# A change to a kernel

A Trainium2 kernel in raw Bass. Each change is traced through the code before it is run; then its result is given, and at the end why.

## The inputs

From the reference program:

~~~python
kernel_name = 'mk_conv_preact_d2_conv_nchw32_r4_d6d470'
~~~

The reference program's inputs, by name, type and shape:

~~~text
x: float32 [8, 32, 64, 64]
L0_conv_W_ih_f: float32 [64, 32]
L0_conv_W_hh_f: float32 [64, 16]
L0_conv_b_ih_f: float32 [64]
L0_conv_b_hh_f: float32 [64]
L0_conv_W_ih_b: float32 [64, 32]
L0_conv_W_hh_b: float32 [64, 16]
L0_conv_b_ih_b: float32 [64]
L0_conv_b_hh_b: float32 [64]
L0_conv_W_lin: float32 [32, 32]
L0_conv_b_lin: float32 [32]
L1_conv_conv_w: float32 [32, 32, 3, 3]
L1_conv_conv_b: float32 [32]
L1_conv_offx_dw_w: float32 [32, 1, 3, 3]
L1_conv_offx_dw_b: float32 [32]
L1_conv_offx_bn_g: float32 [32]
L1_conv_offx_bn_b: float32 [32]
L1_conv_offx_pw_w: float32 [9, 32, 1, 1]
L1_conv_offx_pw_b: float32 [9]
L1_conv_offy_dw_w: float32 [32, 1, 3, 3]
L1_conv_offy_dw_b: float32 [32]
L1_conv_offy_bn_g: float32 [32]
L1_conv_offy_bn_b: float32 [32]
L1_conv_offy_pw_w: float32 [9, 32, 1, 1]
L1_conv_offy_pw_b: float32 [9]
L1_conv_dscx_w: float32 [32, 32, 9]
L1_conv_dscy_w: float32 [32, 32, 9]
L1_conv_fus_w: float32 [32, 96, 1, 1]
L1_conv_fus_bn_g: float32 [32]
L1_conv_fus_bn_b: float32 [32]
~~~

## The kernel

This version passes the check below. Parts that the changes do not touch are left out, as marked.

~~~python
import concourse.bass as bass
from concourse import mybir
from contextlib import ExitStack
F32 = mybir.dt.float32
BF16 = mybir.dt.bfloat16
P = 128
Q = 4
C = 32
S = 64
PIX = S * S
L = 2 * PIX
HID = 16
K = 9
SEQ = 2 * S
DQ = Q * HID
ROWS = 8
CH = ROWS * S
NCH = L // CH
PAD = S + 2
PARTS = 3
NOFF = Q * K
ONE_ROW = PARTS * NOFF
NROW = ONE_ROW + 2
HROWS = ROWS // 2
SL = HROWS * S
NSEL = Q * 4 + 2
GN_EPS = 1e-5
BN_EPS = 1e-5
GN1, GN2, BNX, BNY, BNF = range(5)
(V_BLIN, V_CONVB, V_FG, V_FB, V_G1, V_G2) = range(6)
V_DWB, V_BNG, V_BNB, V_PWB = 6, 8, 10, 12
V_DW = 14
NVEC = V_DW + 18
def build(nc, x, wx, whh, wlin, gate_bias, gate_ind, cw, fus, dsc, pw, dm, vec, avg, sel, pos, out):
    ACT = mybir.ActivationFunctionType
    ALU = mybir.AluOpType
    AX = mybir.AxisListType
    ds = bass.ds
    ctx = ExitStack()
    with ctx:
        def sb(name, shape, dt=F32):
            return ctx.enter_context(nc.sbuf_tensor(name, shape, dt))
        def sem(name):
            return ctx.enter_context(nc.semaphore(name))
# ... lines 45 to 61 left out
        psum = ctx.enter_context(nc.psum_tensor("psum", [P, 8 * CH], F32))
        ps = [psum[:, i * CH:(i + 1) * CH] for i in range(8)]
        xv = xs[:, :].rearrange("p (b f t) -> p b f t", b=2, f=S)
        xg = img[:, 0:L].rearrange("p (b f t) -> p b f t", b=2, f=S)
        pad = img[:, :].rearrange("p (b h w) -> p b h w", b=2, h=PAD)
        acc = seq[:, 0:L]
        hall = seq[:, 0:L].rearrange("p (f b t) -> p f b t", f=S, b=2)
        accv = acc.rearrange("p (b h w) -> p b h w", b=2, h=S)
        o = 0
        def region(n):
            nonlocal o
            o += n
            return wide[:, o - n:o]
        wx_s = region(2 * 4 * DQ).rearrange("p (d g m) -> p d g m", d=2, g=4)
        whh_s = region(4 * P).rearrange("p (g m) -> p g m", g=4)
        wlin_s = region(P)
        gb_f = region(2 * P)[0:12, :].rearrange("p (a m) -> p a m", a=2)
        gb_r = region(P)[0:12, :]
        gb_1 = region(P // 2)[0:12, :].bitcast(BF16)
        gb_2 = region(P // 2)[0:12, :].bitcast(BF16)
        gb_b = region(P // 2)[0:12, :].bitcast(BF16)
        gi_b = region(2 * S)[0:12, :].bitcast(BF16)
        gc = region(2 * 2 * S).rearrange("p (b n) -> p b n", b=2)
        sifo = region(2 * 3 * S).rearrange("p (b n) -> p b n", b=2)
        prod = region(2 * 2 * S).rearrange("p (b n) -> p b n", b=2)
        tc_ = region(2 * S).rearrange("p (b n) -> p b n", b=2)
        hst = region(2 * 2 * S).rearrange("p (s b n) -> p s b n", s=2, b=2)
        xst = region(2 * 2 * 2 * S).rearrange("p (s d b n) -> p s d b n", s=2, d=2, b=2)
        dsc_s = region(2 * K * P)[0:C, :].rearrange("p (a k m) -> p a k m", a=2, k=K)
        f23_s = region(3 * C)[0:C, :].rearrange("p (a m) -> p a m", a=3)
        assert o <= 2 * L
        h_x = wide[:, 0:L]
        h_y = wide[:, L:2 * L]
        hxv = h_x.rearrange("p (b h w) -> p b h w", b=2, h=S)
        hyv = h_y.rearrange("p (b h w) -> p b h w", b=2, h=S)
        hv = (hxv, hyv)
        o = 0
        vt = region(2 * 4 * Q * SL).rearrange("p (a k q n) -> p a k q n", a=2, k=4, q=Q)
        v8 = region(2 * 2 * SL).rearrange("p (a q n) -> p a q n", a=2, q=2)
        yt = region(2 * Q * HROWS * P).rearrange("p (a q r m) -> p a q r m", a=2, q=Q, r=HROWS)
        xc = region(2 * SL).rearrange("p (a n) -> p a n", a=2)
        wm = region(2 * Q * K * C).rearrange("p (a q n) -> p a q n", a=2, q=Q)
        assert o <= 2 * L
        fin = h_y
# ... lines 106 to 110 left out
        ob = [offs[:, a * L:(a + 1) * L] for a in range(2)]
        x_in = sem("x_in"); lstm_in = sem("lstm_in"); conv_in = sem("conv_in"); misc_in = sem("misc_in")
        pos_in = sem("pos_in"); dmask_in = sem("dmask_in"); act_turn = sem("act_turn"); stored = sem("stored")
        mean_in = sem("mean_in"); mean_out = sem("mean_out"); dev_in = sem("dev_in")
        var_out = sem("var_out"); sqrt_in = sem("sqrt_in"); sqrt_out = sem("sqrt_out")
        norm_done = sem("norm_done"); link = sem("link")
        xg_ready = sem("xg_ready"); gb_ready = sem("gb_ready")
        gates_ready = [sem(f"gates_ready{b}") for b in range(2)]
        sig_ready = [sem(f"sig_ready{b}") for b in range(2)]
        prod_ready = [sem(f"prod_ready{b}") for b in range(2)]
        c_ready = [sem(f"c_ready{b}") for b in range(2)]
        tc_ready = [sem(f"tc_ready{b}") for b in range(2)]
        h_ready = [sem(f"h_ready{b}") for b in range(2)]
        xst_ready = sem("xst_ready"); x_used = sem("x_used"); h_stored = sem("h_stored"); hf_stored = sem("hf_stored"); pool_turn = sem("pool_turn")
        lin_ready = sem("lin_ready"); x1_ready = sem("x1_ready")
        fuse_mm = sem("fuse_mm"); zeroed = sem("zeroed"); fuse_ev = sem("fuse_ev"); pool_chain = sem("pool_chain")
        pad_zero = sem("pad_zero"); pad_ready = sem("pad_ready");
        conv_mm = sem("conv_mm"); conv_ev = sem("conv_ev")
        dw_done = sem("dw_done"); relu_done = sem("relu_done")
        off_mm = sem("off_mm"); part1 = sem("part1"); rest1 = sem("rest1")
        part2 = sem("part2"); rest2 = sem("rest2"); part3 = sem("part3"); rows_set = sem("rows_set")
        wm_zero = sem("wm_zero"); wm_ready = sem("wm_ready"); y8_zero = sem("y8_zero")
        xc_ready = sem("xc_ready"); d_ready = sem("d_ready"); d_read = sem("d_read"); v_ready = sem("v_ready")
        y_ready = sem("y_ready"); y_read = sem("y_read"); y8_ready = sem("y8_ready"); y8_read = sem("y8_read")
        out_ready = sem("out_ready"); out_read = sem("out_read"); fin_relu = sem("fin_relu"); fin_ready = sem("fin_ready")
        def pad_rows(b, row, dy, dx, n):
            return pad[:, b, ds(row + dy, n), dx:dx + S]
        UNROLL = 8
        HATS = 9
        def hat_tile(par, i):
            return v8[:, par, :, :] if i == 8 else vt[:, par, i // 2, 2 * (i % 2):2 * (i % 2) + 2, :]
        HAT_STEP = (0, 1, 3, 4, 6, 7, 9, 10, 12)
        D_BANK, Y_BANK, Y8_BANK, O_BANK = (0, 1, 2), (3, 4), 5, (6, 7)
        ND = 3
        NORM_BANK = 7
        CONV_SPLIT = 2
        block = ctx.enter_context(nc.Block())
        @block.sync
        def _(sp):
            for q in range(Q):
                for b in range(2):
                    sp.dma_start(xv[C * q:C * q + C, b], x[2 * q + b]).then_inc(x_in, 16)
            sp.dma_start(wx_s, wx).then_inc(lstm_in, 16)
            sp.dma_start(whh_s, whh).then_inc(lstm_in, 16)
            sp.dma_start(wlin_s, wlin).then_inc(lstm_in, 16)
            sp.wait_ge(lin_ready, NCH)
# ... lines 157 to 167 left out
            sp.wait_ge(stored, 16 * 8 * Q)
        @block.gpsimd
        def _(pool):
            chain = [0]
            def step(ins):
                chain[0] += 1
                ins.then_inc(pool_chain, 1)
                pool.wait_ge(pool_chain, chain[0])
            nc.gpsimd.memset(y8[:, :, :, :, :], 0.0).then_inc(y8_zero, 1)
            nc.gpsimd.memset(gc, 0.0)
            nc.gpsimd.memset(hst, 0.0).then_inc(zeroed, 1)
            nc.gpsimd.nop().then_inc(h_stored, 2)
            def stage_x(f, fb, par):
                nc.gpsimd.tensor_copy(xst[:, par, 0], xg[:, :, f, :])
                nc.gpsimd.tensor_copy(xst[:, par, 1], xg[:, :, fb, :]).then_inc(xst_ready, 1)
            def store_h(f, fb, par, count, staged):
                for b in range(2):
                    pool.wait_ge(h_ready[b], count)
                pool.wait_ge(xst_ready, staged)
                pool.sem_inc(pool_turn, 1)
                nc.gpsimd.tensor_copy(hall[0:DQ, f], hst[0:DQ, par]).then_inc(hf_stored, 1)
                pool.wait_ge(hf_stored, count - 1)
                pool.sem_inc(pool_turn, 1)
                nc.gpsimd.tensor_copy(hall[DQ:P, fb], hst[DQ:P, par]).then_inc(h_stored, 1)
            pool.wait_ge(xg_ready, 2)
            for st in range(2):
                stage_x(st, S - 1 - st, st)
            with pool.Fori(0, S // 2 - 1) as it:
                for par in range(2):
                    pool.wait_ge(x_used, it * 2 + (par + 1))
                    pool.wait_ge(h_stored, it * 2 + (par + 2))
                    pool.sem_inc(pool_turn, 1)
                    stage_x(ds(it * 2 + (par + 2), 1), ds(it * -2 + (S - 3 - par), 1), par)
                    store_h(ds(it * 2 + par, 1), ds(it * -2 + (S - 1 - par), 1), par, it * 2 + (par + 2),
                            it * 2 + (par + 3))
            for st in range(S - 2, S):
                store_h(st, S - 1 - st, st % 2, st + 2, S)
                pool.wait_ge(h_stored, 2 + st + 1)
            pool.wait_ge(x_used, S)
            nc.gpsimd.memset(pad[:, :, 0:PAD:PAD - 1, :], 0.0).then_inc(pad_zero, 1)
            nc.gpsimd.memset(pad[:, :, 1:1 + S, 0:PAD:PAD - 1], 0.0).then_inc(pad_zero, 1)
            pool.wait_ge(part3, 2 + NCH)
            step(nc.gpsimd.memset(wm, 0.0))
            for a in range(2):
                for q in range(Q):
                    s_ = slice(C * q, C * q + C)
                    w3 = wc[s_, a, :].rearrange("p (k o) -> p k o", k=K)
                    nc.gpsimd.tensor_copy(wm[s_, a, q, 0:P].rearrange("p (k o) -> p k o", k=4), w3[:, 0:8:2, :])
                    nc.gpsimd.tensor_copy(wm[s_, a, q, P:2 * P].rearrange("p (k o) -> p k o", k=4), w3[:, 1:8:2, :])
                    last = nc.gpsimd.tensor_copy(wm[s_, a, q, 2 * P:2 * P + C], w3[:, 8, :])
            last.then_inc(wm_ready, 1)
            pool.wait_ge(wm_ready, 1)
            def chunk(a, b, r, g, fresh):
                for par in range(2):
                    if not fresh:
                        pool.wait_ge(y8_ready, r * 2 + (2 * g + par - 1))
                    r4 = ds(r * ROWS + (1 + HROWS * par), HROWS)
                    src = pad[:, b, r4, 1:1 + S] if a == 0 else pad[:, b, 1:1 + S, r4].rearrange("p h w -> p w h")
                    nc.gpsimd.tensor_copy(xc[:, par, :].rearrange("p (r n) -> p r n", r=HROWS), src).then_inc(xc_ready, 1)
            for a in range(2):
                for b in range(2):
                    g0 = a * NCH + b * 8
                    if g0 == 0:
                        chunk(a, b, 0, 0, True)
                    with pool.Fori(1 if g0 == 0 else 0, 8) as r:
                        chunk(a, b, r, g0, False)
        @block.scalar
        def _(act):
            act.dma_start(vecs[:, :], vec).then_inc(misc_in, 16)
            act.dma_start(avgs[:, :, :], avg).then_inc(misc_in, 16)
            act.dma_start(gb_f, gate_bias).then_inc(lstm_in, 16)
            act.dma_start(gi_b, gate_ind.bitcast(BF16)).then_inc(lstm_in, 16)
            act.dma_start(dsc_s, dsc).then_inc(conv_in, 16)
            act.dma_start(f23_s[:, 0:3, :], fus[1]).then_inc(conv_in, 16)
# ... lines 242 to 245 left out
            for a in range(2):
                act.wait_ge(fuse_mm, a + 1)
                nc.scalar.activation(wc[:, a, :], ps[a][:, 0:K * C], ACT.Copy, scale=-1.0).then_inc(fuse_ev, 1)
            act.wait_ge(fuse_mm, 3)
            for n in range(3):
                m = min(4, K - 4 * n) * P
                last = nc.scalar.activation(of[:, K * P + 4 * P * n:K * P + 4 * P * n + m], ps[2 + n][:, 0:m], ACT.Copy)
            nc.scalar.activation(cbias, ps[5][:, 0:1], ACT.Copy).then_inc(fuse_ev, 1)
            def norm_sqrt(i, n):
                act.wait_ge(sqrt_in, i + 1)
                nc.scalar.activation(nt[:, 3, 0:n], nt[:, 2, 0:n], ACT.Sqrt).then_inc(sqrt_out, 1)
            norm_sqrt(GN1, 2)
            def gate_functions(b, par, count):
                act.wait_ge(gates_ready[b], count)
                bank = ps[2 * b + par]
                nc.scalar.activation(sifo[:, b], bank[:, S:4 * S], ACT.Sigmoid)
                nc.scalar.activation(gc[:, b, 0:S], bank[:, 0:S], ACT.Tanh).then_inc(sig_ready[b], 1)
            def cell_tanh(b, count):
                act.wait_ge(c_ready[b], count)
                nc.scalar.activation(tc_[:, b], gc[:, b, S:2 * S], ACT.Tanh).then_inc(tc_ready[b], 1)
            def act_step(par, count, first=False):
                gate_functions(0, par, count)
                if not first:
                    cell_tanh(1, count - 1)
                cell_tanh(0, count)
                gate_functions(1, par, count)
            for st in range(UNROLL):
                act_step(st % 2, st + 1, st == 0)
            with act.Fori(1, S // UNROLL) as it:
                for st in range(UNROLL):
                    act_step(st % 2, it * UNROLL + (st + 1))
            cell_tanh(1, S)
            norm_sqrt(GN2, 2)
            nc.scalar.nop().then_inc(conv_ev, 2)
            with act.Fori(0, NCH // 2) as it:
                for par in range(2):
                    act.wait_ge(conv_mm, it * 2 + (par + 1))
                    nc.scalar.activation(acc[:, ds(it * (2 * CH) + par * CH, CH)], ps[par][:, :], ACT.Identity,
                                         bias=cbias[:, 0:1]).then_inc(conv_ev, 1)
            nc.scalar.nop().then_inc(part3, 2)
            for a in range(2):
                norm_sqrt(BNX + a, 1)
                act.wait_ge(norm_done, BNX + a + 1)
                for n in range(4):
                    v = wide[:, a * L + n * (L // 4):a * L + (n + 1) * (L // 4)]
                    nc.scalar.activation(v, v, ACT.Relu, bias=coef[:, BNX + a, 1, 0:1],
                                         scale=coef[:, BNX + a, 0, 0:1]).then_inc(relu_done, 1)
                with act.Fori(0, NCH // 4) as it:
                    for ready, done in ((off_mm, part1), (rest1, part2), (rest2, part3)):
                        for par in range(2):
                            act.wait_ge(ready, it * 2 + (a * NCH // 2 + par + 1))
                            act.sem_inc(act_turn, 1)
                            nc.scalar.activation(ob[a][0:ONE_ROW + 1, ds(it * (4 * CH) + par * 2 * CH, 2 * CH)],
                                                 psum[0:ONE_ROW + 1, par * 2 * CH:(par + 1) * 2 * CH], ACT.Identity,
                                                 bias=vecs[0:ONE_ROW + 1, V_PWB + a:V_PWB + a + 1]).then_inc(done, 1)
            with act.Fori(0, 2 * NCH) as g:
                for par in range(2):
                    for i in range(HATS):
# ... lines 304 to 313 left out
        def _(dve):
            chain = [0]
            def step(ins):
                chain[0] += 1
                ins.then_inc(link, 1)
                dve.wait_ge(link, chain[0])
            def norm(i, n, eps, gamma, beta):
# ... lines 321 to 331 left out
                dve.wait_ge(var_out, i + 1)
                v.tensor_scalar(t[2], gv, float(eps), None, ALU.add).then_inc(sqrt_in, 1)
                dve.wait_ge(sqrt_out, i + 1)
                step(v.reciprocal(t[4], t[3]))
# ... lines 336 to 348 left out
            def stats_of(src, b):
                for r in range(NCH // 2):
                    n = b * (NCH // 2) + r
                    last = nc.vector.bn_stats(stats[:, n, :], src(b, r))
                return last
            def aggregate(n):
                for j in range(n):
                    k = NCH // n
                    last = nc.vector.bn_aggr(mv[:, j, :], stats[:, j * k:(j + 1) * k, :])
                step(last)
            flat = lambda t: (lambda b, r: t[:, b * PIX + r * CH:b * PIX + (r + 1) * CH])
            dve.wait_ge(x_in, 16 * 2 * Q)
            stats_of(flat(xs), 0)
            step(stats_of(flat(xs), 1))
            aggregate(2)
            dve.wait_ge(misc_in, 32)
            norm(GN1, 2, GN_EPS, None, None)
            for b in range(2):
                nc.vector.tensor_scalar(xg[:, b], xv[:, b], coef[:, GN1, 0, b:b + 1], coef[:, GN1, 1, b:b + 1],
                                        ALU.mult, ALU.add).then_inc(xg_ready, 1)
            dve.wait_ge(lstm_in, 16 * 5)
            step(nc.vector.tensor_tensor(gb_r, gb_f[:, 0, :], gb_f[:, 1, :], ALU.add))
            step(nc.vector.tensor_copy(gb_1, gb_r))
            step(nc.vector.scalar_tensor_tensor(gb_r, gb_1, vecs[0:12, V_G1:V_G1 + 1], gb_r, ALU.mult, ALU.add))
            step(nc.vector.tensor_copy(gb_2, gb_r))
            nc.vector.scalar_tensor_tensor(gb_b, gb_2, vecs[0:12, V_G2:V_G2 + 1], gb_r,
                                           ALU.mult, ALU.add).then_inc(gb_ready, 1)
            dve.wait_ge(zeroed, 1)
            for b in range(2):
                nc.vector.nop().then_inc(h_ready[b], 1)
            def cell(b, count):
                dve.wait_ge(sig_ready[b], count)
                nc.vector.tensor_tensor(prod[:, b], sifo[:, b, 0:2 * S], gc[:, b], ALU.mult).then_inc(prod_ready[b], 1)
                dve.wait_ge(prod_ready[b], count)
                nc.vector.tensor_tensor(gc[:, b, S:2 * S], prod[:, b, 0:S], prod[:, b, S:2 * S], ALU.add
                                        ).then_inc(c_ready[b], 1)
            def hidden(b, par, count):
                dve.wait_ge(h_stored, count)
                dve.wait_ge(tc_ready[b], count)
                nc.vector.tensor_tensor(hst[:, par, b], sifo[:, b, 2 * S:3 * S], tc_[:, b], ALU.mult).then_inc(h_ready[b], 1)
            def dve_step(par, count, first=False):
                cell(0, count)
                if not first:
                    hidden(1, 1 - par, count - 1)
                hidden(0, par, count)
                cell(1, count)
            dve_step(0, 1, True)
            dve_step(1, 2)
            with dve.Fori(1, S // 2) as it:
                for par in range(2):
                    dve_step(par, it * 2 + (par + 1))
            hidden(1, 1, S)
            nc.vector.nop().then_inc(x1_ready, 4)
            with dve.Fori(0, NCH // 2) as it:
                for par in range(2):
                    dve.wait_ge(lin_ready, it * 2 + (par + 1))
                    for b in range(2):
                        xr = xv[:, b, ds(it * 8 + 4 * par, 4), :]
                        nc.vector.scalar_tensor_tensor(
                            xr, ps[4 + par][:, :].rearrange("p (f b t) -> p b f t", f=4, b=2)[:, b],
                            vecs[:, V_BLIN:V_BLIN + 1], xr, ALU.add, ALU.add).then_inc(x1_ready, 1)
            dve.wait_ge(x1_ready, 4 + 2 * NCH)
            stats_of(flat(xs), 0)
            step(stats_of(flat(xs), 1))
            aggregate(2)
            norm(GN2, 2, GN_EPS, None, None)
            dve.wait_ge(pad_zero, 2)
            for b in range(2):
                nc.vector.tensor_scalar(pad[:, b, 1:1 + S, 1:1 + S], xv[:, b], coef[:, GN2, 0, b:b + 1],
                                        coef[:, GN2, 1, b:b + 1], ALU.mult, ALU.add).then_inc(pad_ready, 1)
            dve.wait_ge(pad_ready, 2)
            for a in range(2):
                for t in range(9):
                    for b in range(2):
                        src = pad_rows(b, 0, t // 3, t % 3, S)
                        w = vecs[:, V_DW + 9 * a + t:V_DW + 9 * a + t + 1]
                        if t == 0:
                            ins = nc.vector.tensor_scalar(hv[a][:, b], src, w, vecs[:, V_DWB + a:V_DWB + a + 1],
                                                          ALU.mult, ALU.add)
                        else:
                            dve.wait_ge(dw_done, 18 * a + 2 * t + b - 1)
# ... lines 430 to 436 left out
                norm(BNX + a, 1, BN_EPS, vecs[:, V_BNG + a:V_BNG + a + 1], vecs[:, V_BNB + a:V_BNB + a + 1])
            nc.vector.nop().then_inc(out_read, 2)
            dve.wait_ge(y8_zero, 1)
            def hats(r, g, par):
                for i in range(HATS):
                    v = hat_tile(par, i)
                    dve.wait_ge(d_read, r * (2 * HATS) + (g * 2 * HATS + par * HATS + i + 1))
                    nc.vector.tensor_scalar(v, v, 1.0, 1.0, ALU.min, ALU.subtract).then_inc(v_ready, 1)
                    if i % 2 == 1 and i > 1:
                        evac_y(r, g, par, i // 2 - 1)
                evac_y(r, g, par, 3)
                dve.wait_ge(y8_ready, r * 2 + (2 * g + par + 1))
                for e in range(2):
                    last = nc.vector.tensor_copy(
                        y8[S * e:S * e + S, par, e:Q:2, :, :],
                        ps[Y8_BANK][S * e:S * e + S, 0:2 * HROWS * C].rearrange("p (q r m) -> p q r m", q=2, r=HROWS))
                last.then_inc(y8_read, 1)
            def evac_y(r, g, par, q):
                dve.wait_ge(y_ready, r * (2 * Q) + (g * 2 * Q + par * Q + q + 1))
                nc.vector.tensor_copy(yt[:, par, q, :, :], ps[Y_BANK[q % 2]].rearrange("p (r m) -> p r m", r=HROWS)
                                      ).then_inc(y_read, 1)
            def gather(a, b, r, par, count):
                r4 = ds(r * ROWS + HROWS * par, HROWS)
                v = accv[:, b, r4, :] if a == 0 else accv[:, b, :, r4].rearrange("p h w -> p w h")
                dve.wait_ge(out_ready, count)
                nc.vector.tensor_tensor(v, ps[O_BANK[par]][:, 0:SL].rearrange("p (r n) -> p r n", r=HROWS), v,
                                        ALU.add).then_inc(out_read, 1)
# ... lines 464 to 467 left out
                    def chunk(r, rprev, ahead):
                        hats(r, g0, 0)
                        if ahead:
                            gather(a, b, rprev, 1, r * 2 + 2 * g0)
                        elif g0:
                            gather((g0 // 8 - 1) // 2, (g0 // 8 - 1) % 2, 7, 1, 2 * g0)
                        hats(r, g0, 1)
                        gather(a, b, r, 0, r * 2 + (2 * g0 + 1))
# ... lines 476 to 484 left out
            for c in range(8):
                v = ds(c * (L // 8), L // 8)
                dve.wait_ge(fin_relu, c + 1)
                nc.vector.tensor_tensor(fin[:, v], fin[:, v], xs[:, v], ALU.add).then_inc(fin_ready, 1)
        @block.tensor
        def _(pe):
            mm = nc.tensor.matmul
            def norm_mm(i, n):
                m = avgs[:, 0 if i <= GN2 else 1, :]
                pe.wait_ge(mean_in, i + 1)
                mm(ps[NORM_BANK][:, 0:n], m, nt[:, 0, 0:n], start=True, stop=True).then_inc(mean_out, 1)
                pe.wait_ge(dev_in, i + 1)
                mm(ps[NORM_BANK][:, 8:8 + n], m, nt[:, 1, 0:n], start=True, stop=True).then_inc(var_out, 1)
            pe.wait_ge(conv_in, 16 * 6)
            for a in range(2):
                for k in range(K):
                    last = mm(ps[a][:, k * C:(k + 1) * C], dsc_s[:, a, k, :], f23_s[:, a, :], start=(k == 0), stop=(k == K - 1))
                last.then_inc(fuse_mm, 1)
            for t in range(9):
                last = mm(ps[2 + t // 4][:, (t % 4) * P:(t % 4 + 1) * P], cw_s[:, t, :], fus_s, start=(t % 4 == 0), stop=(t % 4 == 3 or t == 8))
            pe.wait_ge(misc_in, 32)
            mm(ps[5][:, 0:1], fus_s, vecs[:, V_CONVB:V_CONVB + 1], start=True, stop=True).then_inc(fuse_mm, 1)
            norm_mm(GN1, 2)
            def gates_x(b, par, count):
                bank = ps[2 * b + par]
                if b == 0:
                    pe.wait_ge(xst_ready, count)
                mm(bank[:, 0:4 * S], gb_b, gi_b, start=True, stop=False)
                for g in range(4):
                    for d in range(2):
                        last = mm(bank[DQ * d:DQ * d + DQ, g * S:(g + 1) * S], wx_s[:, d, g, :], xst[:, par, d, b],
                                  start=False, stop=False)
                if b == 1:
                    last.then_inc(x_used, 1)
            def gates_h(b, par, count):
                bank = ps[2 * b + par]
                pe.wait_ge(h_ready[b], count)
                for g in range(4):
                    last = mm(bank[:, g * S:(g + 1) * S], whh_s[:, g, :], hst[:, 1 - par, b], start=False, stop=(g == 3))
                last.then_inc(gates_ready[b], 1)
            pe.wait_ge(lstm_in, 16 * 5)
            pe.wait_ge(gb_ready, 1)
            pe.wait_ge(xg_ready, 2)
            pe.wait_ge(fuse_ev, 3)
            for b in range(2):
                gates_x(b, 0, 1)
            def pe_step(par, count, last_step=False):
                for b in range(2):
                    gates_h(b, par, count)
                    if not last_step:
                        gates_x(b, 1 - par, count + 1)
            with pe.Fori(0, S // UNROLL - 1) as it:
                for st in range(UNROLL):
                    pe_step(st % 2, it * UNROLL + (st + 1))
            for st in range(S - UNROLL, S):
                pe_step(st % 2, st + 1, st == S - 1)
            pe.wait_ge(h_stored, 2 + S)
            with pe.Fori(0, NCH // 2) as it:
                for par in range(2):
                    pe.wait_ge(x1_ready, it * 4 + (2 * par + 2))
                    mm(ps[4 + par], wlin_s, seq[:, ds(it * (8 * SEQ) + 4 * par * SEQ, 4 * SEQ)], start=True, stop=True
                       ).then_inc(lin_ready, 1)
            norm_mm(GN2, 2)
            pe.wait_ge(pad_ready, 2)
            def conv(b, lo, hi):
                with pe.Fori(lo, hi) as it:
                    for par in range(2):
                        pe.wait_ge(conv_ev, it * 2 + (8 * b + par + 1))
                        for t in range(9):
                            last = mm(ps[par], cwf[:, t, :], pad_rows(b, it * (2 * ROWS) + ROWS * par, t // 3, t % 3, ROWS),
                                      start=(t == 0), stop=(t == 8))
                        last.then_inc(conv_mm, 1)
            conv(0, 0, 4)
            conv(1, 0, CONV_SPLIT)
# ... lines 559 to 562 left out
            for a in range(2):
# ... lines 564 to 566 left out
                for b in range(2):
                    with pe.Fori(0, 2) as it:
                        for n in range(4):
                            if n % 2 == 0:
# ... lines 571 to 574 left out
                            if n % 2 == 1:
                                last.then_inc(off_mm, 1)
                        for m, (ready, done) in enumerate(((part1, rest1), (part2, rest2))):
                            for n in range(4):
# ... lines 579 to 583 left out
                                if n % 2 == 1:
                                    last.then_inc(done, 1)
            def dist(s, slots, par, off, i):
                if not (isinstance(s, int) and (s + slots) * HATS + i < ND):
                    pe.wait_ge(d_read, s * HATS + (slots * HATS + i - ND + 1))
                for e in range(2):
                    k = 4 * Q + e if i == 8 else 4 * (2 * (i % 2) + e) + i // 2
                    last = mm(ps[D_BANK[i % ND]][:, e * SL:(e + 1) * SL], sels[:, k, :], offs[0:NROW, off],
                              start=(e == 0), stop=(e == 1))
                last.then_inc(d_ready, 1)
            def project(a, s, slots, par, q, r):
                x_r = xc[:, par, r * S:(r + 1) * S]
# ... lines 596 to 600 left out
                if r == HROWS - 1:
                    last.then_inc(y_ready, 1)
                if q == 0 and r == 0 and not (isinstance(s, int) and s + slots < 1):
                    pe.wait_ge(y8_read, s + slots)
# ... lines 605 to 607 left out
                if q == Q - 1 and r == HROWS - 1:
                    last.then_inc(y8_ready, 1)
            GROUPS = HROWS * 5
            STEPS = Q * HROWS
            LEAD = 4
            def product(par, group):
                r, k = group // 5, group % 5
                cols = slice(r * S, (r + 1) * S)
                for q in range(Q):
                    w, v = ((y8[:, par, q, r, :], v8[:, par, q // 2, cols]) if k == 4 else
                            (yt[:, par, q, r, k * C:(k + 1) * C], vt[:, par, k, q, cols]))
                    last = mm(ps[O_BANK[par]][C * q:C * q + C, cols], w, v, start=(group == 0), stop=(group == GROUPS - 1))
                if group == GROUPS - 1:
                    last.then_inc(out_ready, 1)
            def slot(a, s, slots, par, off):
                for i in range(STEPS):
# ... lines 624 to 642 left out
            for a in range(2):
                s0 = 2 * a * NCH
                slot(a, s0, None, 1, ds(a * L, SL))
                with pe.Fori(0, NCH - 1) as g:
                    for par in range(2):
                        slot(a, g * 2, s0 + par, par, ds(g * CH + (a * L + (par + 1) * SL), SL))
                slot(a, 2 * NCH - 2, s0, 0, ds(a * L + L - SL, SL))
                slot(a, 2 * NCH - 2, s0 + 1, 1, None)
            norm_mm(BNF, 1)
def layout(inputs):
    import numpy as np
    f = np.float32
    g = {k: np.asarray(v) for k, v in inputs.items()}
    order = (2, 0, 1, 3)
    wx = np.zeros((P, 2, 4, DQ), f)
    whh = np.zeros((P, 4, P), f)
    wlin = np.zeros((P, P), f)
    gb = np.zeros((12, 2, P), f)
    for q in range(Q):
        for d, n in enumerate("fb"):
            hid = slice(q * HID, (q + 1) * HID)
            col = slice(d * DQ + q * HID, d * DQ + (q + 1) * HID)
            wih, wh = g[f"L0_conv_W_ih_{n}"], g[f"L0_conv_W_hh_{n}"]
            for j, t in enumerate(order):
                wx[q * 32:(q + 1) * 32, d, j, hid] = wih[t * HID:(t + 1) * HID].T
                whh[col, j, col] = wh[t * HID:(t + 1) * HID].T
                for p in range(PARTS):
                    gb[4 * p + j, 0, col] = g[f"L0_conv_b_ih_{n}"][t * HID:(t + 1) * HID]
                    gb[4 * p + j, 1, col] = g[f"L0_conv_b_hh_{n}"][t * HID:(t + 1) * HID]
            wlin[col, q * 32:(q + 1) * 32] = g["L0_conv_W_lin"][:, d * HID:(d + 1) * HID].T
    gi = np.zeros((12, 4 * S), f)
    for p in range(PARTS):
        for j in range(4):
            gi[4 * p + j, j * S:(j + 1) * S] = 1
    cw = np.zeros((P, K, P), f)
    fus = np.zeros((P, P), f)
    fw = g["L1_conv_fus_w"][:, :, 0, 0]
    for q in range(Q):
        s = slice(q * 32, (q + 1) * 32)
        for t in range(9):
            cw[s, t, s] = g["L1_conv_conv_w"][:, :, t // 3, t % 3]
        fus[s, s] = fw[:, 0:32].T
    f23 = np.zeros((C, 3, C), f)
    f23[:, 0] = fw[:, 32:64].T
    f23[:, 1] = fw[:, 64:96].T
    dsc = np.zeros((C, 2, K, P), f)
    pw = np.zeros((P, 2, NROW), f)
    vec = np.zeros((P, NVEC), f)
    for a, n in enumerate("xy"):
        w = g[f"L1_conv_dsc{n}_w"]
        pww, pwb = g[f"L1_conv_off{n}_pw_w"][:, :, 0, 0], g[f"L1_conv_off{n}_pw_b"]
        for q in range(Q):
            s = slice(q * 32, (q + 1) * 32)
            for k in range(K):
                dsc[:, a, k, s] = w[:, :, k]
# ... lines 698 to 728 left out
        rows = np.arange((m + 1) * NOFF, ONE_ROW)
        dm[rows, m, rows] = -1
    pos = np.tile(np.arange(S), L // S)[None].astype(f)
# ... lines 732 to 734 left out
def kernel(**inputs):
# ... lines 736 to 741 left out
    for name, a in layout(inputs).items():
        a = _np.ascontiguousarray(a)
        arrays[f"in_{name}_dram"] = a
        args[name] = nc.dram_tensor(f"in_{name}_dram", a.shape, _mybir.dt.from_np(a.dtype), kind="ExternalInput").ap()
    args["fus"] = (args["fus"], args.pop("f23"))
    out = nc.dram_tensor("out_0_dram", (2 * Q, C, S, S), _mybir.dt.float32, kind="ExternalOutput").ap()
# ... lines 748 to 751 left out
~~~

## The check

Each version is built for the chip and then run in the instruction-level simulator with its race detector on. The run must end, and the outputs must be finite and agree with the reference within bounds. A version can fail by a data race, a semaphore race, a deadlock, NaN or inf, wrong values, a read of memory that it has not written, or a refusal by the build. The simulator fills memory that was never written with NaN and refuses most reads of bytes that still belong to an earlier tile. The race detector takes semaphore waits and drains, with what follows from them, as order. Queue order serves between TensorE's matmuls and transposes, except in the row-tile case below; on another engine it does not order a compute instruction's write after an earlier compute instruction's read, whatever the distance. It also counts as data races, when nothing orders them, two engines on one PSUM bank and 32-partition quadrant, reads included; two matmuls from different row tiles of one tiling mode into one bank and quadrant; and two Pool instructions in which different Q7 cores both read or both write the same 16 partitions, the cores being counted from each operand's start partition. A wait on an engine's compute instruction covers its earlier compute instructions. Most reads of SBUF or PSUM bytes last written under another tensor's name are refused, padding included.

## Change 1, to the kernel above

~~~diff
--- before.py
+++ after.py
@@ -13,6 +13,8 @@
 K = 9
 SEQ = 2 * S
 DQ = Q * HID
+GROUP = 4
+NG = S // GROUP
 ROWS = 8
 CH = ROWS * S
 NCH = L // CH
@@ -85,8 +87,8 @@
         sifo = region(2 * 3 * S).rearrange("p (b n) -> p b n", b=2)
         prod = region(2 * 2 * S).rearrange("p (b n) -> p b n", b=2)
         tc_ = region(2 * S).rearrange("p (b n) -> p b n", b=2)
-        hst = region(2 * 2 * S).rearrange("p (s b n) -> p s b n", s=2, b=2)
-        xst = region(2 * 2 * 2 * S).rearrange("p (s d b n) -> p s d b n", s=2, d=2, b=2)
+        hst = region(2 * GROUP * SEQ).rearrange("p (s n) -> p s n", s=2 * GROUP)
+        xst = region(2 * 2 * GROUP * SEQ).rearrange("p (s d f n) -> p s d f n", s=2, d=2, f=GROUP)
         dsc_s = region(2 * K * P)[0:C, :].rearrange("p (a k m) -> p a k m", a=2, k=K)
         f23_s = region(3 * C)[0:C, :].rearrange("p (a m) -> p a m", a=3)
         assert o <= 2 * L
@@ -122,6 +124,7 @@
         tc_ready = [sem(f"tc_ready{b}") for b in range(2)]
         h_ready = [sem(f"h_ready{b}") for b in range(2)]
         xst_ready = sem("xst_ready"); x_used = sem("x_used"); h_stored = sem("h_stored"); hf_stored = sem("hf_stored"); pool_turn = sem("pool_turn")
+        pe_turn = sem("pe_turn")
         lin_ready = sem("lin_ready"); x1_ready = sem("x1_ready")
         fuse_mm = sem("fuse_mm"); zeroed = sem("zeroed"); fuse_ev = sem("fuse_ev"); pool_chain = sem("pool_chain")
         pad_zero = sem("pad_zero"); pad_ready = sem("pad_ready");
@@ -135,7 +138,7 @@
         out_ready = sem("out_ready"); out_read = sem("out_read"); fin_relu = sem("fin_relu"); fin_ready = sem("fin_ready")
         def pad_rows(b, row, dy, dx, n):
             return pad[:, b, ds(row + dy, n), dx:dx + S]
-        UNROLL = 8
+        UNROLL = 2 * GROUP
         HATS = 9
         def hat_tile(par, i):
             return v8[:, par, :, :] if i == 8 else vt[:, par, i // 2, 2 * (i % 2):2 * (i % 2) + 2, :]
@@ -177,33 +180,39 @@
             nc.gpsimd.memset(gc, 0.0)
             nc.gpsimd.memset(hst, 0.0).then_inc(zeroed, 1)
             nc.gpsimd.nop().then_inc(h_stored, 2)
-            def stage_x(f, fb, par):
-                nc.gpsimd.tensor_copy(xst[:, par, 0], xg[:, :, f, :])
-                nc.gpsimd.tensor_copy(xst[:, par, 1], xg[:, :, fb, :]).then_inc(xst_ready, 1)
-            def store_h(f, fb, par, count, staged):
+            def stage_x(rows, rows_b, par):
+                nc.gpsimd.tensor_copy(xst[:, par, 0].rearrange("p f (b t) -> p f b t", b=2),
+                                      xg[:, :, rows, :].rearrange("p b f t -> p f b t"))
+                nc.gpsimd.tensor_copy(xst[:, par, 1, ::-1].rearrange("p f (b t) -> p f b t", b=2),
+                                      xg[:, :, rows_b, :].rearrange("p b f t -> p f b t")).then_inc(xst_ready, 1)
+            def store_h(rows, rows_b, par, count, stores, staged):
                 for b in range(2):
                     pool.wait_ge(h_ready[b], count)
                 pool.wait_ge(xst_ready, staged)
                 pool.sem_inc(pool_turn, 1)
-                nc.gpsimd.tensor_copy(hall[0:DQ, f], hst[0:DQ, par]).then_inc(hf_stored, 1)
-                pool.wait_ge(hf_stored, count - 1)
+                tile = hst[:, par * GROUP:(par + 1) * GROUP]
+                nc.gpsimd.tensor_copy(hall[0:DQ, rows].rearrange("p f b t -> p f (b t)"), tile[0:DQ]).then_inc(hf_stored, 1)
+                pool.wait_ge(hf_stored, stores)
                 pool.sem_inc(pool_turn, 1)
-                nc.gpsimd.tensor_copy(hall[DQ:P, fb], hst[DQ:P, par]).then_inc(h_stored, 1)
+                nc.gpsimd.tensor_copy(hall[DQ:P, rows_b].rearrange("p f b t -> p f (b t)"), tile[DQ:P, ::-1]
+                                      ).then_inc(h_stored, 1)
             pool.wait_ge(xg_ready, 2)
-            for st in range(2):
-                stage_x(st, S - 1 - st, st)
-            with pool.Fori(0, S // 2 - 1) as it:
+            for n in range(2):
+                stage_x(ds(n * GROUP, GROUP), ds(S - (n + 1) * GROUP, GROUP), n)
+            with pool.Fori(0, NG // 2 - 1) as it:
                 for par in range(2):
                     pool.wait_ge(x_used, it * 2 + (par + 1))
                     pool.wait_ge(h_stored, it * 2 + (par + 2))
                     pool.sem_inc(pool_turn, 1)
-                    stage_x(ds(it * 2 + (par + 2), 1), ds(it * -2 + (S - 3 - par), 1), par)
-                    store_h(ds(it * 2 + par, 1), ds(it * -2 + (S - 1 - par), 1), par, it * 2 + (par + 2),
-                            it * 2 + (par + 3))
-            for st in range(S - 2, S):
-                store_h(st, S - 1 - st, st % 2, st + 2, S)
-                pool.wait_ge(h_stored, 2 + st + 1)
-            pool.wait_ge(x_used, S)
+                    stage_x(ds(it * (2 * GROUP) + (par + 2) * GROUP, GROUP),
+                            ds(it * (-2 * GROUP) + (S - (par + 3) * GROUP), GROUP), par)
+                    store_h(ds(it * (2 * GROUP) + par * GROUP, GROUP),
+                            ds(it * (-2 * GROUP) + (S - (par + 1) * GROUP), GROUP), par,
+                            it * (2 * GROUP) + ((par + 1) * GROUP + 1), it * 2 + (par + 1), it * 2 + (par + 3))
+            for n in range(NG - 2, NG):
+                store_h(ds(n * GROUP, GROUP), ds(S - (n + 1) * GROUP, GROUP), n % 2, (n + 1) * GROUP + 1, n + 1, NG)
+                pool.wait_ge(h_stored, 2 + n + 1)
+            pool.wait_ge(x_used, NG)
             nc.gpsimd.memset(pad[:, :, 0:PAD:PAD - 1, :], 0.0).then_inc(pad_zero, 1)
             nc.gpsimd.memset(pad[:, :, 1:1 + S, 0:PAD:PAD - 1], 0.0).then_inc(pad_zero, 1)
             pool.wait_ge(part3, 2 + NCH)
@@ -255,25 +264,26 @@
                 act.wait_ge(sqrt_in, i + 1)
                 nc.scalar.activation(nt[:, 3, 0:n], nt[:, 2, 0:n], ACT.Sqrt).then_inc(sqrt_out, 1)
             norm_sqrt(GN1, 2)
-            def gate_functions(b, par, count):
+            def gate_functions(b, j, count):
                 act.wait_ge(gates_ready[b], count)
-                bank = ps[2 * b + par]
-                nc.scalar.activation(sifo[:, b], bank[:, S:4 * S], ACT.Sigmoid)
-                nc.scalar.activation(gc[:, b, 0:S], bank[:, 0:S], ACT.Tanh).then_inc(sig_ready[b], 1)
+                c0 = (j % GROUP) * SEQ + b * S
+                gates = psum[:, (j // GROUP) * 4 * CH:(j // GROUP + 1) * 4 * CH].rearrange("p (g n) -> p g n", g=4)[:, :, c0:c0 + S]
+                nc.scalar.activation(sifo[:, b].rearrange("p (g n) -> p g n", g=3), gates[:, 1:4], ACT.Sigmoid)
+                nc.scalar.activation(gc[:, b, 0:S], gates[:, 0], ACT.Tanh).then_inc(sig_ready[b], 1)
             def cell_tanh(b, count):
                 act.wait_ge(c_ready[b], count)
                 nc.scalar.activation(tc_[:, b], gc[:, b, S:2 * S], ACT.Tanh).then_inc(tc_ready[b], 1)
-            def act_step(par, count, first=False):
-                gate_functions(0, par, count)
+            def act_step(j, count, first=False):
+                gate_functions(0, j, count)
                 if not first:
                     cell_tanh(1, count - 1)
                 cell_tanh(0, count)
-                gate_functions(1, par, count)
+                gate_functions(1, j, count)
             for st in range(UNROLL):
-                act_step(st % 2, st + 1, st == 0)
+                act_step(st, st + 1, st == 0)
             with act.Fori(1, S // UNROLL) as it:
                 for st in range(UNROLL):
-                    act_step(st % 2, it * UNROLL + (st + 1))
+                    act_step(st, it * UNROLL + (st + 1))
             cell_tanh(1, S)
             norm_sqrt(GN2, 2)
             nc.scalar.nop().then_inc(conv_ev, 2)
@@ -382,22 +392,24 @@
                 dve.wait_ge(prod_ready[b], count)
                 nc.vector.tensor_tensor(gc[:, b, S:2 * S], prod[:, b, 0:S], prod[:, b, S:2 * S], ALU.add
                                         ).then_inc(c_ready[b], 1)
-            def hidden(b, par, count):
-                dve.wait_ge(h_stored, count)
+            def hidden(b, j, count, group=None):
+                if group is not None:
+                    dve.wait_ge(h_stored, group)
                 dve.wait_ge(tc_ready[b], count)
-                nc.vector.tensor_tensor(hst[:, par, b], sifo[:, b, 2 * S:3 * S], tc_[:, b], ALU.mult).then_inc(h_ready[b], 1)
-            def dve_step(par, count, first=False):
+                nc.vector.tensor_tensor(hst[:, j, b * S:(b + 1) * S], sifo[:, b, 2 * S:3 * S], tc_[:, b], ALU.mult
+                                        ).then_inc(h_ready[b], 1)
+            def dve_step(j, count, group, first=False):
                 cell(0, count)
                 if not first:
-                    hidden(1, 1 - par, count - 1)
-                hidden(0, par, count)
+                    hidden(1, (j - 1) % UNROLL, count - 1)
+                hidden(0, j, count, group if j % GROUP == 0 else None)
                 cell(1, count)
-            dve_step(0, 1, True)
-            dve_step(1, 2)
-            with dve.Fori(1, S // 2) as it:
-                for par in range(2):
-                    dve_step(par, it * 2 + (par + 1))
-            hidden(1, 1, S)
+            for st in range(UNROLL):
+                dve_step(st, st + 1, st // GROUP + 1, st == 0)
+            with dve.Fori(1, S // UNROLL) as it:
+                for st in range(UNROLL):
+                    dve_step(st, it * UNROLL + (st + 1), it * 2 + (st // GROUP + 1))
+            hidden(1, UNROLL - 1, S)
             nc.vector.nop().then_inc(x1_ready, 4)
             with dve.Fori(0, NCH // 2) as it:
                 for par in range(2):
@@ -505,40 +517,47 @@
             pe.wait_ge(misc_in, 32)
             mm(ps[5][:, 0:1], fus_s, vecs[:, V_CONVB:V_CONVB + 1], start=True, stop=True).then_inc(fuse_mm, 1)
             norm_mm(GN1, 2)
-            def gates_x(b, par, count):
-                bank = ps[2 * b + par]
-                if b == 0:
-                    pe.wait_ge(xst_ready, count)
-                mm(bank[:, 0:4 * S], gb_b, gi_b, start=True, stop=False)
+            def gates_x(g, par, group):
+                bank = ps[4 * par + g]
+                if g == 0:
+                    pe.wait_ge(xst_ready, group)
+                mm(bank[:, :], gb_b, gi_b[:, g * S:g * S + 1].to_broadcast([12, GROUP * SEQ]), start=True, stop=False)
+                for d in range(2):
+                    last = mm(bank[DQ * d:DQ * d + DQ, :], wx_s[:, d, g, :], xst[:, par, d].rearrange("p f n -> p (f n)"),
+                              start=False, stop=True)
+                if g == 3:
+                    last.then_inc(x_used, 1)
+            def gates_h(b, j, count):
+                pe.wait_ge(h_ready[b], count)
+                pe.sem_inc(pe_turn, 1)
+                c0 = (j % GROUP) * SEQ + b * S
                 for g in range(4):
                     for d in range(2):
-                        last = mm(bank[DQ * d:DQ * d + DQ, g * S:(g + 1) * S], wx_s[:, d, g, :], xst[:, par, d, b],
-                                  start=False, stop=False)
-                if b == 1:
-                    last.then_inc(x_used, 1)
-            def gates_h(b, par, count):
-                bank = ps[2 * b + par]
-                pe.wait_ge(h_ready[b], count)
-                for g in range(4):
-                    last = mm(bank[:, g * S:(g + 1) * S], whh_s[:, g, :], hst[:, 1 - par, b], start=False, stop=(g == 3))
+                        half = slice(DQ * d, DQ * d + DQ)
+                        last = mm(ps[4 * (j // GROUP) + g][half, c0:c0 + S], whh_s[half, g, half],
+                                  hst[half, (j - 1) % UNROLL, b * S:(b + 1) * S], start=False, stop=True,
+                                  skip_group_check=True)
                 last.then_inc(gates_ready[b], 1)
             pe.wait_ge(lstm_in, 16 * 5)
             pe.wait_ge(gb_ready, 1)
-            pe.wait_ge(xg_ready, 2)
             pe.wait_ge(fuse_ev, 3)
-            for b in range(2):
-                gates_x(b, 0, 1)
-            def pe_step(par, count, last_step=False):
-                for b in range(2):
-                    gates_h(b, par, count)
-                    if not last_step:
-                        gates_x(b, 1 - par, count + 1)
-            with pe.Fori(0, S // UNROLL - 1) as it:
+            for g in range(4):
+                gates_x(g, 0, 1)
+            def pe_step(j, count, group):
+                gates_h(0, j, count)
+                if group is not None:
+                    if j % GROUP == 0 and not (isinstance(count, int) and count == 1):
+                        pe.wait_ge(sig_ready[1], count - 1)
+                    gates_x(j % GROUP, 1 - j // GROUP, group)
+                gates_h(1, j, count)
+            for st in range(UNROLL):
+                pe_step(st, st + 1, st // GROUP + 2)
+            with pe.Fori(1, NG // 2 - 1) as it:
                 for st in range(UNROLL):
-                    pe_step(st % 2, it * UNROLL + (st + 1))
-            for st in range(S - UNROLL, S):
-                pe_step(st % 2, st + 1, st == S - 1)
-            pe.wait_ge(h_stored, 2 + S)
+                    pe_step(st, it * UNROLL + (st + 1), it * 2 + (st // GROUP + 2))
+            for st in range(UNROLL):
+                pe_step(st, S - UNROLL + st + 1, NG if st < GROUP else None)
+            pe.wait_ge(h_stored, 2 + NG)
             with pe.Fori(0, NCH // 2) as it:
                 for par in range(2):
                     pe.wait_ge(x1_ready, it * 4 + (2 * par + 2))
~~~

### Trace

1. Hunks in order.
- Constants GROUP = 4, NG = 16.
- `hst` becomes 8 slots of 128; `xst` becomes [2, 2, 4, 128].
- New semaphore `pe_turn`; UNROLL stays 8.
- Pool: `stage_x` and `store_h` handle four rows at a time; the counts on `x_used`, `h_stored`, `hf_stored`, `xst_ready` become per group.
- ACT: `gate_functions` reads a column window of four banks, (j // 4) * 4 to + 3, instead of the one bank `ps[2 * b + par]`.
- DVE: `hidden` writes slot j and waits on `h_stored` once per group.
- PE: `gates_x` fills one whole bank per gate; `gates_h` runs 64x64 halves into four banks; the `xg_ready` wait goes, a `sig_ready[1]` wait comes.

2. Space in `wide`. The regions are 512 + 512 + 128 + 256 + 128 + 192 + 128 + 256 + 384 + 256 + 128 + 1024 + 2048 + 2304 + 96 = 8352 floats, below 2 * L = 16384. The assert holds.

3. Are the Pool group counts live? Two groups are staged, so `xst_ready` = 2. At it = 0, par = 0 Pool needs `x_used` >= 1 (from the prologue's `gates_x(3, 0, 1)`) and `h_stored` >= 2 (from the nop), stages group 2, then stores group 0 after `h_ready` >= 5, which is the nop plus steps 0 to 3. `hf_stored` >= 1 is its own store. At par = 1, `x_used` >= 2 comes from PE step j = 3, and `h_stored` >= 3 from the store just made. At it = 6, par = 1 it asks for `x_used` >= 14 and `h_stored` >= 15, and stages group 15, the sixteenth. The tail asks for `x_used` >= 16. PE's calls give groups 2, 3, then 4, 5 at it = 1, 14, 15 at it = 6, and 16 in the last four steps. No cycle appears.

4. Who orders the `hst` slots? Step 0 reads slot (0 - 1) % 8 = 7, zeroed by the memset before `zeroed`. Step 8 rewrites slot 0 after `h_stored` >= 3, which is group 0's store completing (initial 2 plus 1). `hidden(1, ...)` for that slot comes later on DVE than the `hidden(0, ...)` that waited. PE's readers of slot 0 belong to step 1 and are upstream of later gates. Closed.

5. Is the PSUM accumulation correct? `gates_x` writes bias into a whole bank with `start=True`, which clears that bank's bits over all four quadrants and sets them. The `wx_s` halves and later the `whh_s` halves add with `start=False`. The bias operand `gi_b[:, g * S:g * S + 1]` is column g * 64 of the indicator, a one in rows 4p + g, broadcast over 512 columns, so gate g gets its bias. The `whh_s` halves take row tile 0 with PSUM partitions 0-63 and row tile 64 with partitions 64-127, hence no common quadrant between the two row tiles. `whh` is block diagonal in direction (`whh[col, j, col]`), so the half products lose nothing. Values follow the old formula.

6. Does dropping `pe.wait_ge(xg_ready, 2)` expose bank 7, the norm bank? `gates_x(3, 1, 2)` writes bank 7. It follows `xst_ready` >= 2, and Pool staged only after `xg_ready` >= 2, which follows DVE's norm. Covered.

7. Does refilling a group collide with ACT's reads? At j = 4, count = 5, PE waits `sig_ready[1]` >= 4 before `gates_x(0, 0, 3)`. That increment is on the tanh of `gate_functions(1, 3, 4)`, so every read of banks 0-3 is complete. At count = 1 no ACT reads of banks 4-7 exist. Closed for refills.

8. Now the reads inside one group, where both b share four banks. First trip:
- PE: `gates_h(0, 0, 1)` writes banks 0-3, columns 0-63, and increments `gates_ready[0]` to 1.
- ACT: `gate_functions(0, 0, 1)` waits for that, then reads `gates[:, 1:4]` (banks 1-3) and `gates[:, 0]` (bank 0) on all 128 partitions.
- PE: `gates_x(0, 1, 2)` fills bank 4; the `sig_ready[1]` wait is skipped as count == 1. Then `gates_h(1, 0, 1)` writes banks 0-3, columns 64-127, after `pe.wait_ge(h_ready[1], 1)`.
Who raises `h_ready[1]` to 1? DVE's `nc.vector.nop().then_inc(h_ready[b], 1)`, long before ACT's read. Does `xst_ready` >= 2 bring ACT in? No, Pool staged before any gate. So nothing puts ACT's read of banks 0-3 before PE's second write to the same banks and quadrants. Different columns do not help: the Trainium skill's PSUM page says that two engines on one bank and quadrant collide even at disjoint columns.

9. Is it only the first trip? For b = 1 later: `gates_h(1, j, c)` waits `h_ready[1]` >= c, from `hidden(1, c - 1)`, which waits `tc_ready[1]` >= c - 1; ACT issues that tanh after `gate_functions(0, j, c)`, and a wait on it covers the earlier read. Closed from c = 2.
For b = 0: `gates_h(0, j + 1, c + 1)` waits `h_ready[0]` >= c + 1, from `hidden(0, c)`, from `tc_ready[0]` >= c. ACT's order is `cell_tanh(0, count)` and then `gate_functions(1, j, count)`. The wait therefore stops short of the b = 1 read. Take c = 2: PE may write step 2's columns 256-319 in banks 0-3 while ACT reads step 1's columns 192-255 there. DVE's `cell(1, c)`, which does need `sig_ready[1]`, comes after `hidden(0, c)`, so it gives no order. `pe.sem_inc(pe_turn, 1)` is an increment nobody waits on. The same holds in a middle trip, for example c = 34 to 35 in banks 0-3. Only a move into the other group of banks avoids it.

10. The removed version used `bank = ps[2 * b + par]`: b = 0 and b = 1 were in different banks and successive steps alternated, which is why these waits sufficed. The new layout shares banks without adding a wait on `sig_ready` at each step.

11. Remaining legality: the reads of several banks by one ACT instruction are three rows of 64 fp32 with step 512, inside `psum`; the skill's errata page says one instruction may read several PSUM banks. The Pool copies use a negative row step in SBUF, inside their tensors. No PSUM reaches Pool.

12. Forecast: the unordered PE write against the ACT read in banks 0-3, met in the first recurrence step and again in most later steps, is a race on every schedule. No earlier build refusal or deadlock was found, and the values would otherwise be right. The expected result is a data race on a PSUM bank.

Verdict before the run: it fails with a data race (chance of passing: 5 in 100).

### Result

The version failed with a data race.

~~~text
PsumBankConflict: PSUM bank conflict (core 0): Activation READ(psum) and the earlier PE WRITE(psum) both use PSUM bank 1, partitions 0-31, and nothing orders them: the earlier instruction is PE instruction #56 and engine Activation is only synchronized with PE instructions through #50.
Prior Instruction I-2401 :  PE Matmult out=[dt.float32@psum_set+576:[[4096, 64], [1, 64]]] in=[dt.float32@wide_set+3840:[[16384, 64], [1, 64]], dt.float32@wide_set+640:[[16384, 64], [1, 64]]] start_tensor_calc=False stop_tensor_calc=True tile_size=(64, 64) tile_position=(0, 0) 
Current Instruction I-450 : ACT Activation wait:S[gates_ready0]>=1 out=[dt.float32@wide_set+2112:[[16384, 128], [1, 192]]] in=[dt.float32@psum_set+512:[[4096, 128], [512, 3], [1, 64]], 0, 1, 0] func=ActivationFunctionType.Sigmoid 
~~~

## Trying a fix

Steps 8 and 9 found this. I-2401 writes bank 1 at `psum` offset 576, columns 64-127 for b = 1; I-450 reads offset 512 after `gates_ready0` >= 1. `gates_h` must wait on the other half's `sig_ready` before each write into shared banks.

~~~diff
--- before.py
+++ after.py
@@ -529,4 +529,8 @@
                     last.then_inc(x_used, 1)
             def gates_h(b, j, count):
+                if b == 1:
+                    pe.wait_ge(sig_ready[0], count)
+                elif j % GROUP:
+                    pe.wait_ge(sig_ready[1], count - 1)
                 pe.wait_ge(h_ready[b], count)
                 pe.sem_inc(pe_turn, 1)
~~~

The b = 1 write now follows ACT's b = 0 read of that step, and the b = 0 write follows the previous b = 1 read. At `j % GROUP == 0` the banks change and the refill wait remains. Each awaited increment needs only gates that PE issued earlier, so no cycle appears. The remaining risk is a later fault that the first trip hid, such as in group accumulation or copies. Chance of passing: 87 in 100.

The patched version passed the check.

The run confirms that both waits together pass; neither was tested alone, and it was not run on a chip. The patch cures the fault, giving up the overlap of one half's recurrent matmuls with ACT's read of the other. "Before each write" is too wide: b = 0 gets none where `j % GROUP == 0`. "Needs only gates that PE issued earlier" omits DVE and Pool stores; that chain still starts from earlier PE work.

## Why change 1 failed

Two engines on one PSUM bank and 32-partition quadrant need an order even at disjoint columns: the check and the Trainium skill's PSUM page say so. Before the change `bank = ps[2 * b + par]` gave each half its own bank per parity.

A chip can give wrong results where the accesses overlap: the page reports a TensorE write against a ScalarE read raising `PSUM_COLLISION`, with wrong data read. This kernel on a chip: not run.

The trace in hindsight. The forecast was right. Step 8 decided it.

Step 7 is false in "At count = 1 no ACT reads of banks 4-7 exist". ACT earlier copies `ps[2 + n]`, which reaches bank 4, and `ps[5]`; what orders them is `pe.wait_ge(fuse_ev, 3)` (two increments for `wc`, one for `cbias`). The conclusion of that step stands.

Step 9's second race follows from the code, though no message names it; the patched version orders it with `sig_ready[1]` >= `count - 1`. Step 3 is false in "16 in the last four steps": `NG if st < GROUP else None` issues group 16 in the first four of the last eight steps. Its conclusion stands. The pass also agrees with steps 3 and 4 that the group counts are live and the `hst` slots are ordered, in the simulator only.

To carry over. When a PSUM layout is regrouped so that two interleaved streams share banks, check for each matmul whether it is ordered after the other engine's last earlier read of that bank and 32-partition quadrant, whichever stream that read serves; disjoint columns give no protection.
